# Conditioned transformer layer: modulated layer norms, attention and gelu feed-forward

A Trainium2 kernel in raw Bass, and a series of changes to it. Each change is traced through the code, then its result is given.

The kernel computes one transformer layer whose two layer norms are scaled and shifted from a conditioning input, first attention and then the feed-forward part. Operands are split into high and low parts so that three or four float32r products stand for one precise matmul. In the attention part every engine but gpsimd runs its own stream of 64 `tau` steps per pass, with neighbouring batches in flight in one pass; the first and last passes are unrolled and the middle ones sit in a `Fori` loop. The tensor engine writes PSUM banks, the scalar and vector engines evacuate them, gpsimd normalises, and the sync engine moves data through `staging`, `stack`, `sums` and `rows`. Semaphores whose counts grow with the batch number order producers, readers and slot reuse, also between instructions of one engine.

## The inputs

The reference program's inputs, by name, type and shape:

~~~text
x: float32 [16, 512, 512]
cond_1024: float32 [16, 512]
L0_cond_ln1_w: float32 [512]
L0_cond_ln1_b: float32 [512]
L0_cond_ln2_w: float32 [512]
L0_cond_ln2_b: float32 [512]
L0_cond_wq: float32 [512, 512]
L0_cond_bq: float32 [512]
L0_cond_wk: float32 [512, 512]
L0_cond_bk: float32 [512]
L0_cond_wv: float32 [512, 512]
L0_cond_bv: float32 [512]
L0_cond_wo: float32 [512, 512]
L0_cond_bo: float32 [512]
L0_cond_wt_attn: float32 [512, 1024]
L0_cond_bt_attn: float32 [1024]
L0_cond_wt_ffn: float32 [512, 1024]
L0_cond_bt_ffn: float32 [1024]
L0_cond_w1: float32 [512, 2048]
L0_cond_b1: float32 [2048]
L0_cond_w2: float32 [2048, 512]
L0_cond_b2: float32 [512]
~~~

## The kernel

This version passes the check below. Parts that the changes do not touch are left out, as marked.

~~~python
from contextlib import ExitStack
import concourse.bass as bass
from concourse import mybir
ALU = mybir.AluOpType
ACT = mybir.ActivationFunctionType
AX = mybir.AxisListType
F32 = mybir.dt.float32
F32R = mybir.dt.float32r
P = 128
HI, LO = 0, 1
PASSES = [(HI, HI), (HI, LO), (LO, HI)]
Q_LO, Q_HI, K_HI, K_LO = range(4)
STACK_PARTS = [slice(Q_HI, K_HI + 1), slice(Q_LO, K_HI + 1, 2), slice(Q_HI, K_LO + 1, 2)]
EPS = 1e-5
DMA = 16
def r(ap):
    return ap.bitcast(F32R)
def wait(eng, sem, value):
    if isinstance(value, int) and value <= 0:
        return
    eng.wait_ge(sem, value)
def waits(eng, met, *pairs):
    for _, value in pairs:
        if not isinstance(value, int):
            eng.compute_val(value)
    eng.wait_ge(met, 1)
    for sem, value in pairs:
        wait(eng, sem, value)
def conditioned_layer(nc, x, cond, ln1_w, ln1_b, ln2_w, ln2_b, wq, bq, wk, bk, wv, bv, wo, bo,
                      wt_attn, bt_attn, wt_ffn, bt_ffn, w1, b1, w2, b2, attn_out, out):
    NB, T, D = x.shape
    F = w1.shape[1]
    HD = 32
    NH = D // HD
    TT = T // P
    KD = D // P
    KF = F // P
    HG = P // HD
    NG = NH // HG
    RING = 8
    SUB = 4
    VW = 2 * HD + 1
    SCALE = float(HD) ** -0.5
    assert TT == SUB and KD == SUB and NG == SUB and NH == 16 and T == 512 and D == 512
    VECS = [("ln1_w", ln1_w), ("ln1_b", ln1_b), ("ln2_w", ln2_w), ("ln2_b", ln2_b), ("bq", bq), ("bk", bk),
# ... lines 46 to 53 left out
    with ExitStack() as whole:
        def sb(ctx, name, shape):
            return ctx.enter_context(nc.sbuf_tensor(name, shape, F32))
        def sem(name):
            return whole.enter_context(nc.semaphore(name))
# ... lines 59 to 67 left out
        ps = [whole.enter_context(nc.psum_tensor(f"ps{i}", [P, 512], F32)) for i in range(8)]
# ... lines 69 to 83 left out
        with nc.Block() as block:
            @block.sync
            def _(sp):
                for name, v in VECS:
                    n = v.shape[0] // P
                    sp.dma_start(vec_rows[col[name]:col[name] + n, :],
                                 v.rearrange("(r c) -> r c", c=P)).then_inc(vec_landed, DMA)
                sp.dma_start(cond_rows[:], cond).then_inc(cond_landed, DMA)
                for n, w in (("k", wk), ("q", wq), ("v", wv), ("o", wo)):
                    sp.dma_start(w_raw[n][:], w.rearrange("(k p) n -> p k n", p=P)).then_inc(w_landed[n], DMA)
                sp.wait_ge(w_lo_done, 4)
            @block.gpsimd
            def _(pool):
                pool.memset(ident[:], 0.0).then_inc(ident_zero, 1)
                pool.wait_ge(ident_zero, 1)
                pool.affine_select(out=ident[:], in_=ident[:], compare_op=ALU.not_equal, fill=1.0, base=0,
                                   pattern=[[-1, P]], channel_multiplier=1).then_inc(ident_done, 1)
                pool.memset(minus_half[:], -0.5).then_inc(half_done, 1)
                pool.wait_ge(half_done, 1)
            @block.tensor
            def _(pe):
                pe.wait_ge(ident_done, 1)
                pe.wait_ge(vec_landed, DMA * len(VECS))
                pe.transpose(ps[0][:, 0:n_vec], vec_rows[:], ident[0:n_vec, 0:n_vec]).then_inc(vec_turned, 1)
                pe.wait_ge(cond_landed, DMA)
                for k in range(KD):
                    last = pe.transpose(ps[1][:, k * NB:(k + 1) * NB], cond_rows[:, k * P:(k + 1) * P],
                                        ident[0:NB, 0:NB])
                last.then_inc(cond_turned, 1)
                pe.wait_ge(condT_done, 1)
                pe.wait_ge(wt_landed, 2 * DMA)
                for i in range(2):
                    for m in range(2 * KD):
                        for k in range(KD):
                            last = pe.matmul(ps[2][:, (8 * i + m) * NB:(8 * i + m + 1) * NB],
                                             wt_raw[i][:, k, m * P:(m + 1) * P], condT[:, k, :],
                                             start=(k == 0), stop=(k == KD - 1))
                last.then_inc(mod_ready, 1)
            @block.scalar
            def _(act):
                for i, w in enumerate((wt_attn, wt_ffn)):
                    act.dma_start(wt_raw[i][:], w.rearrange("(k p) n -> p k n", p=P)).then_inc(wt_landed, DMA)
                for n in ("k", "q", "v", "o"):
                    act.wait_ge(w_landed[n], DMA)
                    act.activation(r(w_at[n][:, HI]), w_raw[n][:], ACT.Copy).then_inc(w_hi_done, 1)
            @block.vector
            def _(dve):
                dve.wait_ge(vec_turned, 1)
                dve.tensor_copy(vec[:], ps[0][:, 0:n_vec]).then_inc(vec_done, 1)
                dve.wait_ge(cond_turned, 1)
                dve.tensor_copy(condT[:].rearrange("p k b -> p (k b)"), ps[1][:, 0:KD * NB]).then_inc(condT_done, 1)
                for i, n in enumerate(("k", "q", "v", "o")):
                    dve.wait_ge(w_hi_done, i + 1)
                    dve.tensor_tensor(r(w_at[n][:, LO]), w_raw[n][:], w_at[n][:, HI], ALU.subtract).then_inc(w_lo_done, 1)
                dve.wait_ge(mod_ready, 1)
                dve.wait_ge(vec_done, 1)
                step = 0
                for i, (w_c, b_c, t_c) in enumerate(((col["ln1_w"], col["ln1_b"], col["bt_attn"]),
                                                    (col["ln2_w"], col["ln2_b"], col["bt_ffn"]))):
                    for f in range(KD):
                        shift_ps = ps[2][:, (8 * i + f) * NB:(8 * i + f + 1) * NB]
                        scale_ps = ps[2][:, (8 * i + KD + f) * NB:(8 * i + KD + f + 1) * NB]
                        dve.tensor_scalar(one_plus[:], scale_ps, vec[:, t_c + KD + f:t_c + KD + f + 1], 1.0,
                                          ALU.add, ALU.add).then_inc(mod_step, 1)
                        dve.wait_ge(mod_step, step + 1)
                        dve.tensor_scalar(mod[:, i, 0, f, :], one_plus[:], vec[:, w_c + f:w_c + f + 1], None,
                                          ALU.mult).then_inc(mod_step, 1)
                        dve.tensor_scalar(shift_part[:], one_plus[:], vec[:, b_c + f:b_c + f + 1],
                                          vec[:, t_c + f:t_c + f + 1], ALU.mult, ALU.add).then_inc(mod_step, 1)
                        dve.wait_ge(mod_step, step + 3)
                        dve.tensor_tensor(mod[:, i, 1, f, :], shift_part[:], shift_ps, ALU.add).then_inc(mod_step, 1)
                        step += 4
                        dve.wait_ge(mod_step, step)
# ... lines 157 to 175 left out
        ST, S, G, TR, U = ps[0:2], ps[2:4], ps[4:6], ps[6], ps[7]
        def whole_slot(t):
            return [SUB * t + s for s in range(SUB)]
        UNITS = [("k", 0, 2, whole_slot(0)), ("q", 0, 2, whole_slot(1)), ("v", 0, 2, whole_slot(2)),
# ... lines 180 to 184 left out
        EVACUATED_AT = {i: subs[-1] + 1 for i, (_, _, _, subs) in enumerate(UNITS)}
        TURNS = sorted([(SUB * t + 1, "neg", (t + 2) // NH, (t + 2) % NH // 2) for t in range(0, NH, 2)]
                       + [(27, "x", 1, 0), (29, "x", 1, 1), (31, "x", 1, 2), (35, "x", 1, 3)])
        X_COPY_AT = {28: 0, 30: 1, 32: 2, 36: 3}
        ATTN_AT = {37: (0, 0), 49: (0, 1), 1: (-1, 2), 17: (-1, 3)}
        RECIP_AT = {23: (0, 0), 39: (0, 1), 55: (0, 2), 7: (-1, 3)}
        STACK_AT = {0: [(0, 6)], 1: [(0, 7)], 10: [(0, 8)], 11: [(0, 9)], 13: [(0, 10)], 16: [(0, 11)],
# ... lines 192 to 210 left out
        def unit_index(kind, b, n):
            if kind in "qk":
                return 2 * KD * b + 2 * n + (kind == "q")
            return 4 * b + n
        def unit_exists(live, i):
            return UNITS[i][1] in live
# ... lines 217 to 230 left out
        def turn_bank_freed(b, i):
            freed = {"neg": neg_copied, "x": xt_copied}
            j, back = i - 1, 0
            while True:
# ... lines 235 to 243 left out
                return freed[kind], (8 if kind == "neg" else KD) * (b - back + rel) + n + 1
        def passes(eng, one_pass):
            one_pass(-1, {1})
            one_pass(0, {0, 1})
            with eng.Fori(1, NB - 1) as b:
                one_pass(b, {-1, 0, 1})
            one_pass(NB - 1, {-1, 0})
            one_pass(NB, {-1})
        def lagging(tau, lag):
            u = tau - lag
            return (0 if u >= 0 else -1), (u % 64) // SUB, u % SUB
        ones_done = sem("ones_done")
        with nc.Block() as block:
            @block.tensor
            def _(pe):
                pe.wait_ge(ones_done, 2)
                def project(b, i, part):
                    kind, rel, n, subs = UNITS[i]
                    bank, bb = G[i % 2], b + rel
                    if part == 0:
                        wait(pe, *bank_freed(b, None, i))
                    if kind in "qk":
# ... lines 266 to 283 left out
                    else:
                        for m in range(4 * part, 4 * part + 4):
                            g, j = m // 3, m % 3
                            a, c = PASSES[j]
                            if n == 0 and j == 0:
                                wait(pe, attn_lo, NG * bb + g + 1)
                            last = pe.matmul(bank[:], r(attnT[:, a, g, n * P:(n + 1) * P]),
                                             r(w_at["o"][:, c, g, :]), start=(m == 0), stop=(m == 11))
                        if part == 2:
                            last.then_inc(o_ready, 1)
                def one_pass(b, live):
                    for tau in range(64):
                        t, s = tau // SUB, tau % SUB
                        if 0 in live:
                            n = 64 * b + tau
                            wait(pe, exp_done, n - 1)
                            if s == 0 and t % 2 == 0:
                                wait(pe, neg_landed[t // 2 % 2], DMA * (4 * b + t // 4 + 1))
                            pe.matmul(ST[tau % 2][:], r(stack[0:97, t % RING, 1, s * P:(s + 1) * P]),
                                      r(stack[0:97, t % RING, 0, :]), start=True, stop=True).then_inc(st_ready, 1)
                        rel, h = (t + 4) // NH, (t + 4) % NH
                        if rel in live:
                            m = 64 * (b + rel) + SUB * h + s
                            wait(pe, max_done, m - 1)
                            if s == 0:
                                wait(pe, stack_landed[h % RING], 3 * DMA * (2 * (b + rel) + h // RING + 1))
                            pe.matmul(S[tau % 2][:], r(stack[0:96, h % RING, 0, s * P:(s + 1) * P]),
                                      r(stack[0:96, h % RING, 1, :]), start=True, stop=True).then_inc(s_ready, 1)
                        for i, (_, rel, _, subs) in enumerate(UNITS):
                            if tau in subs and rel in live:
                                project(b, i, tau - subs[0])
                        for i, (at, kind, rel, n) in enumerate(TURNS):
                            if at != tau or rel not in live:
                                continue
                            if kind == "neg":
                                wait(pe, max_done, 64 * (b + rel) + 8 * n + 8)
                                wait(pe, *turn_bank_freed(b, i))
                                for q in range(TT):
                                    last = pe.transpose(TR[0:2, q * P:(q + 1) * P], neg_max[:, n % 2, q, :], ident[:])
                                last.then_inc(neg_turned, 1)
                            else:
                                wait(pe, z_done, TT * (b + rel + 1))
                                wait(pe, *turn_bank_freed(b, i))
                                for q in range(TT):
                                    last = pe.transpose(TR[:, q * P:(q + 1) * P], xz[:, q, n * P:(n + 1) * P], ident[:])
                                last.then_inc(x_turned, 1)
                        rel, h, kt = lagging(tau, 3)
                        if rel in live:
                            n = 64 * (b + rel) + SUB * h + kt
                            wait(pe, split_done, n + 1)
                            if kt == 0:
                                wait(pe, u_copied, NH * (b + rel) + h)
                            if kt == 0 and h % 8 == 0:
                                wait(pe, v_lo, 4 * (b + rel) + 2 + h // 4)
                            pe.matmul(U[0:VW, :], r(v_op[:, kt, h, :]), r(p_hi[:, n_ring(kt), :]),
                                      start=(kt == 0), stop=False)
                            pe.matmul(U[0:VW, :], r(v_op[:, kt, h, :]), r(p_lo[:, n_ring(kt), :]),
                                      start=False, stop=(kt == TT - 1)).then_inc(av_done, 1)
                def n_ring(kt):
                    return kt
                passes(pe, one_pass)
            @block.scalar
            def _(act):
                def evacuate(b, i):
                    kind, rel, n, _ = UNITS[i]
                    bank, bb = G[i % 2], b + rel
                    if kind in "qk":
                        wait(act, qk_ready, unit_index(kind, bb, n) + 1)
                        if kind == "k":
                            for j in range(HG):
                                wait(act, stack_landed[(n + 1) % 2 * HG + j], 3 * DMA * (2 * bb + (n + 1) // 2))
                        part, bias = (K_HI, col["bk"]) if kind == "k" else (Q_HI, col["bq"])
                        act.activation(r(staging[:, part, :]), bank[:], ACT.Identity,
                                       bias=vec[:, bias + n:bias + n + 1]).then_inc(qk_hi, 1)
                    elif kind == "v":
                        wait(act, v_ready, 4 * bb + n + 1)
                        wait(act, av_done, 64 * bb - 32 if n < 2 else 64 * bb)
                        k, h = 2 * (n % 2), 8 * (n // 2)
                        act.activation(r(v_op[:, k:k + 2, h:h + 8, 0:HD]),
                                       bank[:].rearrange("p (k h e) -> p k h e", k=2, h=8), ACT.Copy).then_inc(v_hi, 1)
                    else:
                        wait(act, o_ready, 4 * bb + n + 1)
                        wait(act, y_stored[n % 2], DMA * (2 * bb + n // 2))
                        act.activation(y_sb[:, n % 2, :], bank[:], ACT.Copy).then_inc(y_copied, 1)
                def one_pass(b, live):
                    for tau in range(64):
                        t, s = tau // SUB, tau % SUB
                        if 0 in live:
                            n = 64 * b + tau
                            wait(act, st_ready, n + 1)
                            wait(act, av_done, n - 3)
                            act.activation(r(p_hi[:, tau % 4, :]), ST[tau % 2][:], ACT.Exp, scale=SCALE)
                            wait(act, split_done, n - 1)
                            act.activation(p_full[:, tau % 2, :], ST[tau % 2][:], ACT.Exp,
                                           scale=SCALE).then_inc(exp_done, 1)
                        if s == 0:
                            rel, h = (0, t - 2) if t >= 2 else (-1, t + NH - 2)
                            if rel in live:
                                bb, g = b + rel, h // HG
                                wait(act, u_copied, NH * bb + h + 1)
                                if h % HG == 0:
                                    wait(act, attn_lo, NG * bb + g - 1)
                                j = h % HG
                                for c in range(2):
                                    act.dma_start(halves[HD * j:HD * (j + 1), g % 2, c, :],
                                                  u_sb[HD * c:HD * (c + 1), h % 2, :]).then_inc(halves_landed[h % 2], DMA)
                        for at, kind, rel, n in TURNS:
                            if kind == "neg" and at + 1 == tau and rel in live:
# ... lines 392 to 394 left out
                                p0 = 64 * (n % 2)
                                act.activation(r(rows[p0:p0 + 2, :]), TR[0:2, :], ACT.Copy).then_inc(neg_copied, 1)
                        if tau in X_COPY_AT and 1 in live:
                            f, bb = X_COPY_AT[tau], b + 1
# ... lines 399 to 405 left out
                        if tau in ATTN_AT and ATTN_AT[tau][0] in live:
                            rel, g = ATTN_AT[tau]
                            bb = b + rel
                            wait(act, normed, NG * bb + g + 1)
                            wait(act, o_ready, 4 * bb)
                            act.activation(r(attnT[:, HI, g, :]), halves[:, g % 2, 0, :], ACT.Identity,
                                           bias=vec[:, col["bv"] + g:col["bv"] + g + 1]).then_inc(attn_hi, 1)
                        if s == 3:
                            rel, h = (0, t - 1) if t >= 1 else (-1, NH - 1)
                            if rel in live:
                                bb = b + rel
                                wait(act, av_done, 64 * bb + SUB * h + 4)
                                wait(act, halves_landed[h % 2], 2 * DMA * (8 * bb + h // 2))
                                wait(act, sum_landed[h % 2], DMA * (8 * bb + h // 2))
                                act.activation(u_sb[:, h % 2, :], U[0:VW, :], ACT.Copy).then_inc(u_copied, 1)
                passes(act, one_pass)
            @block.vector
            def _(dve):
                dve.memset(v_op[:, :, :, 2 * HD:VW], 1.0).then_inc(ones_done, 1)
                dve.memset(stack[96:97, :, 1, :], 1.0).then_inc(ones_done, 1)
                def evacuate(b, i):
                    kind, rel, n, _ = UNITS[i]
                    bank, bb = G[i % 2], b + rel
                    if kind in "qk":
                        wait(dve, qk_hi, unit_index(kind, bb, n) + 1)
                        hi, lo, bias = (K_HI, K_LO, col["bk"]) if kind == "k" else (Q_HI, Q_LO, col["bq"])
                        dve.scalar_tensor_tensor(r(staging[:, lo, :]), bank[:], vec[:, bias + n:bias + n + 1],
                                                 staging[:, hi, :], ALU.add, ALU.subtract).then_inc(qk_lo, 1)
                    elif kind == "v":
                        wait(dve, v_hi, 4 * bb + n + 1)
                        k, h = 2 * (n % 2), 8 * (n // 2)
                        dve.tensor_tensor(r(v_op[:, k:k + 2, h:h + 8, HD:2 * HD]),
                                          bank[:].rearrange("p (k h e) -> p k h e", k=2, h=8),
                                          v_op[:, k:k + 2, h:h + 8, 0:HD], ALU.subtract).then_inc(v_lo, 1)
                def one_pass(b, live):
                    for tau in range(64):
                        t, s = tau // SUB, tau % SUB
                        rel, h = (t + 4) // NH, (t + 4) % NH
                        if rel in live:
                            bb = b + rel
                            wait(dve, s_ready, 64 * bb + SUB * h + s + 1)
                            if s == 0 and h % 2 == 0:
                                wait(dve, neg_turned, 8 * bb + h // 2 - 1)
                            dve.tensor_reduce(neg_max[:, h // 2 % 2, s, h % 2:h % 2 + 1], S[tau % 2][:], AX.X,
# ... lines 450 to 459 left out
                        if 1 in live and tau in (8, 10, 12, 14):
                            i = (tau - 8) // 2
                            wait(dve, x_landed, DMA * (b + 2))
                            wait(dve, mv_done, TT * (b + 1))
                            dve.bn_stats(stats[:, i, :], xz[:, i, :]).then_inc(stats_done, 1)
                        if 1 in live and tau in (9, 11, 13, 15):
                            i = (tau - 9) // 2
                            waits(dve, half_done, (stats_done, TT * (b + 1) + i + 1),
                                  (z_done, TT * (b + 1)))
                            dve.bn_aggr(mean_var[:, i, :], stats[:, i, :]).then_inc(mv_done, 1)
                        if tau - 1 in X_COPY_AT and 1 in live:
                            f, bb = X_COPY_AT[tau - 1], b + 1
                            if f == 0:
                                wait(dve, qk_ready, 2 * KD * bb)
                                wait(dve, v_ready, 4 * bb)
# ... lines 475 to 479 left out
                        if tau in RECIP_AT and RECIP_AT[tau][0] in live:
                            rel, g = RECIP_AT[tau]
                            bb = b + rel
                            for i in range(2):
                                wait(dve, sum_landed[i], DMA * (8 * bb + 2 * g + 2))
                            wait(dve, recip_row_landed, DMA * (NG * bb + g))
                            dve.reciprocal(recips[:], sums[:]).then_inc(recip_done, 1)
                        if tau - 1 in ATTN_AT and ATTN_AT[tau - 1][0] in live:
                            rel, g = ATTN_AT[tau - 1]
                            bb = b + rel
                            wait(dve, attn_hi, NG * bb + g + 1)
                            dve.scalar_tensor_tensor(r(attnT[:, LO, g, :]), halves[:, g % 2, 0, :],
                                                     vec[:, col["bv"] + g:col["bv"] + g + 1], attnT[:, HI, g, :],
                                                     ALU.add, ALU.subtract).then_inc(attn_lo, 1)
                passes(dve, one_pass)
            @block.gpsimd
            def _(pool):
                def normalise(bb, g):
                    for i in range(2):
                        wait(pool, halves_landed[i], 2 * DMA * (8 * bb + 2 * g + 2))
                    a = halves[:, g % 2, 0, :]
                    pool.tensor_tensor(a, a, halves[:, g % 2, 1, :], ALU.add).then_inc(halves_added, 1)
                    wait(pool, halves_added, NG * bb + g + 1)
                    wait(pool, recip_b_landed, HG * DMA * (NG * bb + g + 1))
                    pool.tensor_tensor(a, a, recip_b[:], ALU.mult).then_inc(normed, 1)
                def one_pass(b, live):
                    if -1 in live:
                        normalise(b - 1, 3)
                    if 1 in live:
                        bb = b + 1
                        waits(pool, half_done, (mv_done, TT * (bb + 1)))
                        pool.tensor_scalar(neg_mean[:], mean_var[:, :, 0], -1.0, 0.0, ALU.mult, ALU.add).then_inc(moments_done, 1)
                        pool.tensor_scalar(var_eps[:], mean_var[:, :, 1], EPS, 1.0, ALU.add, ALU.mult).then_inc(moments_done, 1)
                        wait(pool, moments_done, 2 * (bb + 1))
                        pool.tensor_tensor(rstd[:], var_eps[:], minus_half[:], ALU.pow).then_inc(rstd_done, 1)
                        waits(pool, half_done, (rstd_done, bb + 1))
                        for i in range(TT):
                            pool.tensor_scalar(xz[:, i, :], xz[:, i, :], neg_mean[:, i:i + 1], rstd[:, i:i + 1],
                                               ALU.add, ALU.mult).then_inc(z_done, 1)
                    if 0 in live:
                        for g in range(3):
                            normalise(b, g)
                passes(pool, one_pass)
            @block.sync
            def _(sp):
                def one_pass(b, live):
                    for tau in range(64):
                        t, s = tau // SUB, tau % SUB
                        if tau == 0 and 1 in live:
                            waits(sp, half_done, (x_turned, KD * (b + 1)))
                            sp.dma_start(xz[:], x_v[bass.ds(b + 1, 1)].rearrange("o p t d -> (o p) t d")
                                         ).then_inc(x_landed, DMA)
                        for rel, h in STACK_AT.get(tau, ()):
                            if rel not in live:
                                continue
                            bb, g, j = b + rel, h // HG, h % HG
                            waits(sp, half_done, (qk_lo, 2 * KD * bb + 2 * g + 2),
                                  (st_ready, 64 * bb + SUB * (h - RING) + 4))
                            for i, parts in enumerate(STACK_PARTS):
                                sp.dma_start(stack[HD * i:HD * (i + 1), h % RING, :, :],
                                             staging[HD * j:HD * (j + 1), parts, :]).then_inc(stack_landed[h % RING], DMA)
                        if s == 0:
                            rel, h = (0, t - 2) if t >= 2 else (-1, t + NH - 2)
                            if rel in live:
                                bb, j = b + rel, h % HG
                                waits(sp, half_done, (u_copied, NH * bb + h + 1),
                                      (recip_done, NG * bb + h // HG))
                                sp.dma_start(sums[16 * j:16 * j + 16, :], u_sb[2 * HD:VW, h % 2, :]
                                             ).then_inc(sum_landed[h % 2], DMA)
                        for at, kind, rel, n in TURNS:
                            if kind == "neg" and at + 2 == tau and rel in live:
                                bb, p0 = b + rel, 64 * (n % 2)
                                wait(sp, neg_copied, 8 * bb + n + 1)
                                h = 2 * n % RING
                                sp.dma_start(stack[96:97, h:h + 2, 0, :], rows[p0:p0 + 2, :]
                                             ).then_inc(neg_landed[n % 2], DMA)
                        for at in (tau - 1, tau - 3):
                            if at not in RECIP_AT or RECIP_AT[at][0] not in live:
                                continue
                            rel, g = RECIP_AT[at]
                            bb = b + rel
                            if at == tau - 1:
                                waits(sp, half_done, (recip_done, NG * bb + g + 1),
                                      (recip_b_landed, HG * DMA * (NG * bb + g)))
                                sp.dma_start(rows[32:32 + HG, :], recips[:]).then_inc(recip_row_landed, DMA)
                            else:
                                waits(sp, half_done, (recip_row_landed, DMA * (NG * bb + g + 1)),
                                      (normed, NG * bb + g))
                                for j in range(HG):
                                    sp.dma_start(recip_b[HD * j:HD * (j + 1), :],
                                                 rows[32 + j:33 + j, :].unsqueeze(1).broadcast_to([1, HD, T])
                                                 ).then_inc(recip_b_landed, DMA)
                        for i, (kind, rel, n, _) in enumerate(UNITS):
                            if kind == "o" and EVACUATED_AT[i] + 1 == tau and rel in live:
                                bb = b + rel
                                waits(sp, half_done, (y_copied, 4 * bb + n + 1))
                                sp.dma_start(y_v[bass.ds(bb, 1), :, n, :].rearrange("o p d -> (o p) d"),
                                             y_sb[:, n % 2, :]).then_inc(y_stored[n % 2], DMA)
                passes(sp, one_pass)
                for i in range(2):
                    sp.wait_ge(y_stored[i], DMA * 2 * NB)
        part1.close()
# ... lines 582 to 590 left out
        PIECES = []
# ... lines 592 to 599 left out
        with nc.Block() as block:
            @block.sync
            def _(sp):
                for i, (src, _, shape) in enumerate(PIECES):
                    wait(sp, fw_lo, i - 1)
                    sp.dma_start(shape(raw[i % 2][:]), src).then_inc(fw_landed[i % 2], DMA)
            @block.scalar
            def _(act):
                for i, (_, dst, shape) in enumerate(PIECES):
                    act.wait_ge(fw_landed[i % 2], DMA * (i // 2 + 1))
                    act.activation(r(dst[HI]), shape(raw[i % 2][:]), ACT.Copy).then_inc(fw_hi, 1)
            @block.vector
            def _(dve):
                for i, (_, dst, shape) in enumerate(PIECES):
                    dve.wait_ge(fw_hi, i + 1)
                    dve.tensor_tensor(r(dst[LO]), shape(raw[i % 2][:]), dst[HI], ALU.subtract).then_inc(fw_lo, 1)
                dve.wait_ge(fw_lo, len(PIECES))
# ... lines 617 to 625 left out
        ACC, HB, TB = ps[0:4], ps[4:6], ps[6:8]
        TURN_AT = {8: 0, 9: 1, 10: 2, 11: 3}
# ... lines 628 to 632 left out
        down_done, acc_read = sem("down_done"), sem("acc_read")
        def ffn_passes(eng, one_pass):
            one_pass(-1, 1, {1})
            one_pass(0, 0, {0, 1})
            one_pass(1, 1, {-1, 0, 1})
            with eng.Fori(2, NB - 2, 2) as b:
                one_pass(b, 0, {-1, 0, 1})
                one_pass(b + 1, 1, {-1, 0, 1})
            one_pass(NB - 2, 0, {-1, 0, 1})
            one_pass(NB - 1, 1, {-1, 0})
            one_pass(NB, 0, {-1})
        with nc.Block() as block:
            @block.tensor
            def _(pe):
                def one_pass(b, par, live):
                    for c in range(KF):
                        if 0 in live:
                            wait(pe, gelu_done, KF * b + c - 1)
                            for k in range(KD):
                                if c == 0:
                                    wait(pe, fn_lo, KD * b + k + 1)
                                for j, (a, d) in enumerate(PASSES):
                                    last = pe.matmul(HB[c % 2][:], r(w1_sb[:, a, k, c * P:(c + 1) * P]),
                                                     r(fnT[:, par, d, k, :]), start=(k == 0 and j == 0),
                                                     stop=(k == KD - 1 and j == 2))
                            last.then_inc(h_ready, 1)
                        rel, cc = (0, c - 1) if c else (-1, KF - 1)
                        if rel in live:
                            bb = b + rel
                            wait(pe, hid_lo, KF * bb + cc + 1)
                            for q in range(TT):
                                if cc == 0:
                                    wait(pe, acc_read, TT * bb)
                                for j, (a, d) in enumerate(PASSES):
                                    last = pe.matmul(ACC[q][:], r(hid[:, cc % 2, a, q * P:(q + 1) * P]),
                                                     r(w2_sb[:, d, cc, :]), start=(cc == 0 and j == 0),
                                                     stop=(cc == KF - 1 and j == 2))
                            last.then_inc(down_done, 1)
                        if c in TURN_AT and 1 in live:
                            f, bb = TURN_AT[c], b + 1
                            wait(pe, fz_done, TT * (bb + 1))
                            wait(pe, ft_copied, KD * bb + f - 1)
                            for q in range(TT):
                                last = pe.transpose(TB[f % 2][:, q * P:(q + 1) * P], yz[:, q, f * P:(f + 1) * P], ident[:])
                            last.then_inc(f_turned, 1)
                ffn_passes(pe, one_pass)
            @block.scalar
            def _(act):
                def one_pass(b, par, live):
                    for c in range(KF):
                        if 0 in live:
                            wait(act, h_ready, KF * b + c + 1)
                            wait(act, hid_lo, KF * b + c - 1)
                            act.activation(hid_full[:, c % 2, :], HB[c % 2][:], ACT.Gelu,
                                           bias=vec[:, col["b1"] + c:col["b1"] + c + 1]).then_inc(gelu_done, 1)
                        if c in TURN_AT and 1 in live:
                            f, bb = TURN_AT[c], b + 1
                            wait(act, f_turned, KD * bb + f + 1)
                            wait(act, fn_lo, KD * bb + f)
                            act.activation(ft[:], TB[f % 2][:], ACT.Identity, bias=mod[:, 1, 1, f, bass.ds(bb, 1)],
                                           scale=mod[:, 1, 0, f, bass.ds(bb, 1)]).then_inc(ft_copied, 1)
                ffn_passes(act, one_pass)
            @block.vector
            def _(dve):
                def one_pass(b, par, live):
                    for c in range(KF):
                        if 0 in live:
                            wait(dve, gelu_done, KF * b + c + 1)
                            wait(dve, down_done, KF * b + c - 1)
                            dve.tensor_copy(r(hid[:, c % 2, HI, :]), hid_full[:, c % 2, :]).then_inc(hid_hi, 1)
                            wait(dve, hid_hi, KF * b + c + 1)
                            dve.tensor_tensor(r(hid[:, c % 2, LO, :]), hid_full[:, c % 2, :], hid[:, c % 2, HI, :],
                                              ALU.subtract).then_inc(hid_lo, 1)
                        if c == 0 and -1 in live:
                            wait(dve, down_done, KF * b)
                            wait(dve, b2_added, TT * b)
                            for q in range(TT):
                                dve.tensor_tensor(res[:, 1 - par, q, :], ACC[q][:], res[:, 1 - par, q, :],
                                                  ALU.add).then_inc(acc_read, 1)
                        if c in (4, 5, 6, 7) and 1 in live:
                            i, bb = c - 4, b + 1
                            wait(dve, res_done, TT * bb + i + 1)
                            wait(dve, fmv_done, TT * bb)
                            dve.bn_stats(stats[:, i, :], res[:, 1 - par, i, :]).then_inc(fstats_done, 1)
                            waits(dve, half_done, (fstats_done, TT * bb + i + 1),
                                  (fz_done, TT * bb))
                            dve.bn_aggr(mean_var[:, i, :], stats[:, i, :]).then_inc(fmv_done, 1)
                        if c in TURN_AT and 1 in live:
                            f, bb = TURN_AT[c], b + 1
                            wait(dve, ft_copied, KD * bb + f + 1)
                            wait(dve, h_ready, KF * b)
                            dve.tensor_copy(r(fnT[:, 1 - par, HI, f, :]), ft[:]).then_inc(fn_hi, 1)
                            wait(dve, fn_hi, KD * bb + f + 1)
                            dve.tensor_tensor(r(fnT[:, 1 - par, LO, f, :]), ft[:], fnT[:, 1 - par, HI, f, :],
                                              ALU.subtract).then_inc(fn_lo, 1)
                ffn_passes(dve, one_pass)
            @block.gpsimd
            def _(pool):
                pool.wait_ge(bias_landed, 2 * DMA)
                def one_pass(b, par, live):
                    if 1 not in live:
                        return
                    bb, o = b + 1, 1 - par
                    wait(pool, in_landed[o], DMA * (bb + 2 - o))
                    for i in range(TT):
                        pool.tensor_tensor(res[:, o, i, :], res[:, o, i, :], yz[:, i, :], ALU.add).then_inc(summed, 1)
                    for i in range(TT):
                        wait(pool, summed, TT * bb + i + 1)
                        pool.tensor_tensor(res[:, o, i, :], res[:, o, i, :], bo_b[:], ALU.add).then_inc(res_done, 1)
                    waits(pool, half_done, (fmv_done, TT * (bb + 1)))
                    pool.tensor_scalar(neg_mean[:], mean_var[:, :, 0], -1.0, 0.0, ALU.mult, ALU.add).then_inc(fmoments_done, 1)
                    pool.tensor_scalar(var_eps[:], mean_var[:, :, 1], EPS, 1.0, ALU.add, ALU.mult).then_inc(fmoments_done, 1)
                    wait(pool, fmoments_done, 2 * (bb + 1))
                    pool.tensor_tensor(rstd[:], var_eps[:], minus_half[:], ALU.pow).then_inc(frstd_done, 1)
                    waits(pool, half_done, (frstd_done, bb + 1))
                    for i in range(TT):
                        pool.tensor_scalar(yz[:, i, :], res[:, o, i, :], neg_mean[:, i:i + 1], rstd[:, i:i + 1],
                                           ALU.add, ALU.mult).then_inc(fz_done, 1)
                    for i in range(TT):
                        pool.tensor_tensor(res[:, o, i, :], res[:, o, i, :], b2_b[:], ALU.add).then_inc(b2_added, 1)
                ffn_passes(pool, one_pass)
            @block.sync
            def _(sp):
                sp.dma_start(bo_b[:], bo.rearrange("(a d) -> a d", a=1).partition_broadcast(P)).then_inc(bias_landed, DMA)
                sp.dma_start(b2_b[:], b2.rearrange("(a d) -> a d", a=1).partition_broadcast(P)).then_inc(bias_landed, DMA)
                def one_pass(b, par, live):
                    if -1 in live:
                        bb = b - 1
                        for q in range(TT):
                            waits(sp, half_done, (acc_read, TT * bb + q + 1))
                            sp.dma_start(out_v[bass.ds(bb, 1), :, q, :].rearrange("o p d -> (o p) d"),
                                         res[:, 1 - par, q, :]).then_inc(out_stored[1 - par], DMA)
                    if 1 in live:
                        bb, o = b + 1, 1 - par
                        waits(sp, half_done, (out_stored[o], TT * DMA // 2 * (bb - o)),
                              (f_turned, KD * bb))
                        sp.dma_start(res[:, o], x_v[bass.ds(bb, 1)].rearrange("o p t d -> (o p) t d")).then_inc(in_landed[o], DMA)
                        sp.dma_start(yz[:], y_v[bass.ds(bb, 1)].rearrange("o p t d -> (o p) t d")).then_inc(in_landed[o], DMA)
                ffn_passes(sp, one_pass)
                for i in range(2):
                    sp.wait_ge(out_stored[i], TT * DMA * NB // 2)
        part2.close()
_INS = ["x", "cond_1024"] + ["L0_cond_" + n for n in (
    "ln1_w", "ln1_b", "ln2_w", "ln2_b", "wq", "bq", "wk", "bk", "wv", "bv", "wo", "bo",
    "wt_attn", "bt_attn", "wt_ffn", "bt_ffn", "w1", "b1", "w2", "b2")]
def kernel(**inputs):
# ... lines 779 to 784 left out
    for name in _INS:
        a = _np.ascontiguousarray(inputs[name])
        arrays[f"in_{name}_dram"] = a
        args.append(nc.dram_tensor(f"in_{name}_dram", a.shape, _mybir.dt.from_np(a.dtype), kind="ExternalInput").ap())
    shape = arrays["in_x_dram"].shape
    args.append(nc.dram_tensor("attn_out_dram", shape, _mybir.dt.float32, kind="Internal").ap())
    args.append(nc.dram_tensor("out_0_dram", shape, _mybir.dt.float32, kind="ExternalOutput").ap())
# ... lines 792 to 795 left out
~~~

## The check

Each version is built for the chip and then run in the instruction-level simulator with its race detector on. The run must end, and the outputs must be finite and agree with the reference within bounds. A version can fail by a data race (a PSUM bank conflict among them), a semaphore race, a deadlock, NaN or inf, wrong values, a read of memory that it has not written, or a refusal by the build. The simulator fills memory that was never written with NaN and refuses most reads of bytes that still belong to an earlier tile.

## Change 1, to the kernel above

~~~diff
--- before.py
+++ after.py
@@ -542,8 +542,9 @@
                             rel, h = (0, t - 2) if t >= 2 else (-1, t + NH - 2)
                             if rel in live:
                                 bb, j = b + rel, h % HG
-                                waits(sp, half_done, (u_copied, NH * bb + h + 1),
-                                      (recip_done, NG * bb + h // HG))
+                                wait(sp, u_copied, NH * bb + h + 1)
+                                if j == 0:
+                                    wait(sp, recip_done, NG * bb + h // HG)
                                 sp.dma_start(sums[16 * j:16 * j + 16, :], u_sb[2 * HD:VW, h % 2, :]
                                              ).then_inc(sum_landed[h % 2], DMA)
                         for at, kind, rel, n in TURNS:
@@ -559,12 +560,12 @@
                             rel, g = RECIP_AT[at]
                             bb = b + rel
                             if at == tau - 1:
-                                waits(sp, half_done, (recip_done, NG * bb + g + 1),
-                                      (recip_b_landed, HG * DMA * (NG * bb + g)))
+                                wait(sp, recip_done, NG * bb + g + 1)
+                                wait(sp, recip_b_landed, HG * DMA * (NG * bb + g))
                                 sp.dma_start(rows[32:32 + HG, :], recips[:]).then_inc(recip_row_landed, DMA)
                             else:
-                                waits(sp, half_done, (recip_row_landed, DMA * (NG * bb + g + 1)),
-                                      (normed, NG * bb + g))
+                                wait(sp, recip_row_landed, DMA * (NG * bb + g + 1))
+                                wait(sp, normed, NG * bb + g)
                                 for j in range(HG):
                                     sp.dma_start(recip_b[HD * j:HD * (j + 1), :],
                                                  rows[32 + j:33 + j, :].unsqueeze(1).broadcast_to([1, HD, T])
~~~

In the sync engine's attention pass, three `waits` calls become plain `wait` calls, and the `recip_done` wait before the `sums` DMA is made only when `j == 0`. Two things are to be checked: whether every DMA into `sums` follows the `reciprocal` that read the previous group's sums, and whether the plain waits order the DMAs through `recips`, `rows` and `recip_b` after the writes and reads they depend on.

`sums` is filled by one DMA per head, four per group, and read by `dve.reciprocal(recips[:], sums[:])`, which raises `recip_done` once per group. At `j == 0` of group g the sync engine waits for NG * bb + g, a count that includes the reciprocal of group g - 1. The DMAs for `j` of 1 to 3 stand later in the same stream, and a semaphore wait is made on the issuing sequencer before dispatch, so they are behind that wait too. Group 3 spans two passes, but its head 12 waits at t = 14, ahead of heads 14 and 15 in the next pass.

The plain waits keep every count. The `rows` DMA waits for `recip_done` of NG * bb + g + 1, so `recips` is written, and for `recip_b_landed` of 64 * (NG * bb + g), so the four earlier broadcasts have read `rows`. The broadcasts wait for `recip_row_landed` and for `normed`, the last reader of `recip_b`. `recips` is rewritten only after `recip_row_landed`. The dropped `half_done` count concerns `minus_half`, which none of these DMAs touches.

Verdict: it passes the check.

Result: the version passed the check.

## Change 2, to the kernel above

~~~diff
--- before.py
+++ after.py
@@ -20,11 +20,10 @@
         return
     eng.wait_ge(sem, value)
 def waits(eng, met, *pairs):
-    for _, value in pairs:
-        if not isinstance(value, int):
-            eng.compute_val(value)
-    eng.wait_ge(met, 1)
-    for sem, value in pairs:
+    held = [(sem, value if isinstance(value, int) else eng.snap(value)) for sem, value in pairs]
+    if any(not isinstance(value, int) for _, value in held):
+        eng.wait_ge(met, 1)
+    for sem, value in held:
         wait(eng, sem, value)
 def conditioned_layer(nc, x, cond, ln1_w, ln1_b, ln2_w, ln2_b, wq, bq, wk, bk, wv, bv, wo, bo,
                       wt_attn, bt_attn, wt_ffn, bt_ffn, w1, b1, w2, b2, attn_out, out):
@@ -421,8 +420,6 @@
                 passes(act, one_pass)
             @block.vector
             def _(dve):
-                dve.memset(v_op[:, :, :, 2 * HD:VW], 1.0).then_inc(ones_done, 1)
-                dve.memset(stack[96:97, :, 1, :], 1.0).then_inc(ones_done, 1)
                 def evacuate(b, i):
                     kind, rel, n, _ = UNITS[i]
                     bank, bb = G[i % 2], b + rel
@@ -494,6 +491,8 @@
                 passes(dve, one_pass)
             @block.gpsimd
             def _(pool):
+                pool.memset(v_op[:, :, :, 2 * HD:VW], 1.0).then_inc(ones_done, 1)
+                pool.memset(stack[96:97, :, 1, :], 1.0).then_inc(ones_done, 1)
                 def normalise(bb, g):
                     for i in range(2):
                         wait(pool, halves_landed[i], 2 * DMA * (8 * bb + 2 * g + 2))
~~~

`waits` now snaps its non-integer counts and waits on `half_done` only when there is one, and the two memsets of ones move from the vector engine to gpsimd. Two things are to be checked: whether each engine has registers for all the values `eng.snap` produces, and whether `ones_done` reaches 2 only after both `v_op` and `stack` hold their ones.

An integer count is kept as it is, so only the `Fori` body snaps. `waits` gets at most two pairs, and a snapped value is last used inside its own call, so at most two such values are live at once. `half_done` is raised in the first block, where gpsimd waits for it.

Each memset adds 1 on completion, so `ones_done` is 2 only when both are finished. The two are now consecutive gpsimd instructions with no wait between them. The first covers 128 partitions, so Q7 core 6 writes partitions 96 to 111. The second is a single channel starting at partition 96; the check deals an instruction's channels to cores from its start partition, so it counts core 0 as the writer.

The Trainium skill ("GPSIMD Engine Reference") states that consecutive Pool instructions are no barrier between cores. Core 0 can begin the 4096-element fill while core 6 still writes `v_op`. The bytes differ, yet two cores write the same 16 partitions unordered. The later `neg_mean` write is not held behind the `stack` memset either, but it issues after this pair, which already races.

Verdict: it fails with a data race.

Result: the version failed with a data race.

~~~text
RaceCondition: Serialization hazard (Pool instruction with Q7 core 6 writing SBUF partitions 96-111 then Pool instruction with Q7 core 0 writing SBUF partitions 96-111): the earlier instruction is Pool instruction #9 and engine Pool is only synchronized with Pool instructions through #8 when the current instruction issues; two Q7 cores both reading, or both writing, the same 16 SBUF partitions at the same time can corrupt data and hang the Pool engine (seen on trn2 hardware). Make the Pool engine wait for the earlier instruction's completion before it issues the current one.
Earlier instruction:
I-6306 :  PL Memset out=[dt.float32@v_op_set+64:[[4160, 128], [65, 64]]] mode=Const constant=1065353216  update:S[ones_done]++1
Current instruction:
[cut]
~~~

## Change 3, to the kernel above

~~~diff
--- before.py
+++ after.py
@@ -744,7 +744,7 @@
                     pool.tensor_scalar(var_eps[:], mean_var[:, :, 1], EPS, 1.0, ALU.add, ALU.mult).then_inc(fmoments_done, 1)
                     wait(pool, fmoments_done, 2 * (bb + 1))
                     pool.tensor_tensor(rstd[:], var_eps[:], minus_half[:], ALU.pow).then_inc(frstd_done, 1)
-                    waits(pool, half_done, (frstd_done, bb + 1))
+                    wait(pool, frstd_done, bb + 1)
                     for i in range(TT):
                         pool.tensor_scalar(yz[:, i, :], res[:, o, i, :], neg_mean[:, i:i + 1], rstd[:, i:i + 1],
                                            ALU.add, ALU.mult).then_inc(fz_done, 1)
@@ -759,13 +759,13 @@
                     if -1 in live:
                         bb = b - 1
                         for q in range(TT):
-                            waits(sp, half_done, (acc_read, TT * bb + q + 1))
+                            wait(sp, acc_read, TT * bb + q + 1)
                             sp.dma_start(out_v[bass.ds(bb, 1), :, q, :].rearrange("o p d -> (o p) d"),
                                          res[:, 1 - par, q, :]).then_inc(out_stored[1 - par], DMA)
                     if 1 in live:
                         bb, o = b + 1, 1 - par
-                        waits(sp, half_done, (out_stored[o], TT * DMA // 2 * (bb - o)),
-                              (f_turned, KD * bb))
+                        wait(sp, out_stored[o], TT * DMA // 2 * (bb - o))
+                        wait(sp, f_turned, KD * bb)
                         sp.dma_start(res[:, o], x_v[bass.ds(bb, 1)].rearrange("o p t d -> (o p) t d")).then_inc(in_landed[o], DMA)
                         sp.dma_start(yz[:], y_v[bass.ds(bb, 1)].rearrange("o p t d -> (o p) t d")).then_inc(in_landed[o], DMA)
                 ffn_passes(sp, one_pass)
~~~

In the FFN part, `waits` calls before the `yz` normalisation, the `out_v` stores and the `res` and `yz` loads become plain `wait` calls. Two things are to be checked: whether the `frstd_done` wait makes `rstd` complete before the normalisation reads it, and whether `acc_read`, `out_stored[o]` and `f_turned` still keep each DMA behind the last accesses to its buffers.

`rstd` is written by `pool.tensor_tensor(rstd[:], var_eps[:], minus_half[:], ALU.pow)`, which raises `frstd_done` once per batch on completion. The plain wait for bb + 1 therefore includes this batch's write before any of the four normalisations reads `rstd`. `neg_mean` is covered by the earlier wait for `fmoments_done` of 2 * (bb + 1). The removed `half_done` wait adds nothing, because gpsimd waits for the memset of `minus_half` in the first block.

Each store waits for `acc_read` of TT * bb + q + 1, and the vector engine adds `ACC[q]` into `res` in the order of `q`, so row q is final. A batch makes four stores of 16, and (bb - o) / 2 earlier batches share the slot, giving 64 * (bb - o) / 2 = 32 * (bb - o), the `out_stored[o]` count; every old store has read `res[:, o]`. `yz` is last read by the transposes, which raise `f_turned` four times per batch, so KD * bb covers all earlier batches. The transposes follow `fz_done`, so gpsimd's accesses to `yz` are covered too. Every DMA stays behind its buffer's last access.

Verdict: it passes the check.

Result: the version passed the check.
